# A change to a kernel

A Trainium2 kernel in raw Bass. Each change is traced through the code before it is run; then its result is given, and at the end why.

## The inputs

The reference program's inputs, by name, type and shape:

~~~text
L0_attn_a_x: float32 [4, 1024, 128]
L0_attn_a_wq: float32 [128, 128]
L0_attn_a_aq: float32 [16, 128]
L0_attn_a_bq: float32 [128, 16]
L0_attn_a_wk: float32 [128, 128]
L0_attn_a_ak: float32 [16, 128]
L0_attn_a_bk: float32 [128, 16]
L0_attn_a_wv: float32 [128, 128]
L0_attn_a_av: float32 [16, 128]
L0_attn_a_bv: float32 [128, 16]
L0_attn_a_wo: float32 [128, 128]
L0_attn_a_ao: float32 [16, 128]
L0_attn_a_bo: float32 [128, 16]
L0_attn_b_Wq: float32 [128, 128]
L0_attn_b_bq: float32 [128]
L0_attn_b_Wkd: float32 [128, 64]
L0_attn_b_bkd: float32 [64]
L0_attn_b_Wku: float32 [32, 256]
L0_attn_b_bku: float32 [256]
L0_attn_b_Wo: float32 [128, 128]
L0_attn_b_bo: float32 [128]
L0_ffn_router_w: float32 [8, 128]
L0_ffn_w1: float32 [8, 512, 128]
L0_ffn_w2: float32 [8, 128, 512]
~~~

## The kernel

This version passes the check below. Parts that the changes do not touch are left out, as marked.

~~~python
from contextlib import ExitStack
import concourse.bass as bass
from concourse import mybir
ALU = mybir.AluOpType
ACT = mybir.ActivationFunctionType
AX = mybir.AxisListType
F32 = mybir.dt.float32
BF16 = mybir.dt.bfloat16
U32 = mybir.dt.uint32
I32 = mybir.dt.int32
P = 128
D = 128
B = 4
S = 1024
NT = B * S
TILES = NT // P
H = 16
HD = D // H
EPS = 1e-5
NEG = -1e30
HG = 4
ROWG = 2
SLOTS = HG // ROWG
GROUPS = B * (H // HG)
QB = S // P
CH = 512
PARTS = 3
VW = 32
LARGE = [(0, 2), (1, 1), (2, 0), (0, 1), (1, 0), (0, 0)]
SMALL = [(1, 2), (2, 1), (2, 2)]
LROWS = len(LARGE) * HD
SROWS = len(SMALL) * HD
MROW = SROWS
AROWS = LROWS
E_N = 8
FF = 512
FC = FF // P
PAIRS = 2 * TILES
STEP = 8
UNROLL = 8
XTILES = -(-((PAIRS * P + E_N * (P - 1)) // P) // UNROLL) * UNROLL
UNITS = [(0, 0), (0, 3), (0, 2), (0, 1),
         (1, 0), (1, 1), (1, 2), (1, 3), (1, 7), (1, 6), (1, 5), (1, 4)]
NU = len(UNITS)
NDIAG = sum(j >= 4 * c for c, j in UNITS)
LAST = {c: max(u for u, (cc, _) in enumerate(UNITS) if cc == c) for c in (0, 1)}
LOW_KEYS_LAST = UNITS.index((1, 3))
PBUF = 4
LAG = 2
def unit_cols(u):
    c, j = UNITS[u]
    q0 = max(P * j, CH * c)
    return q0, CH * (c + 1) - q0
WAYS = 6
BY_DIAGONAL, BY_PAST = 3, 4
POSITIONS = (0, 2, 1, 3)
def max_steps():
    steps = []
    for half in range(2):
# ... lines 60 to 63 left out
        steps += [("diagonal", half, None, s) for s in range(SLOTS)]
    return steps
STEPS = max_steps()
BANKS = ROWG * len(STEPS)
LOW_STEPS = sum(half == 0 for _, half, _, _ in STEPS)
# ... lines 69 to 122 stand in the diff
class Norm:
    def __init__(self, nc, ctx, tag, x, xn, xnT, ident):
        sb = lambda n, s: ctx.enter_context(nc.sbuf_tensor(f"{tag}_{n}", s, F32))
        sem = lambda n: ctx.enter_context(nc.semaphore(f"{tag}_{n}"))
        self.nc, self.x, self.xn, self.xnT, self.ident = nc, x, xn, xnT, ident
        self.stats = sb("stats", [P, TILES, 6])
        self.mv = sb("mv", [P, TILES, 2])
        self.rstd = sb("rstd", [P, TILES])
        self.v, self.w = sb("v", [P, 4]), sb("w", [P, 4])
        self.bits = ctx.enter_context(nc.sbuf_tensor(f"{tag}_bits", [P, 4], I32))
        self.bank = [ctx.enter_context(nc.psum_tensor(f"{tag}_xT{i}", [P, CH], F32)) for i in range(2)]
        self.steps, self.xn_ready, self.xn_pool = sem("norm_steps"), sem("xn_ready"), sem("xn_pool")
        self.turned, self.copied = sem("turned"), sem("copied")
        self.sems = [self.steps, self.xn_ready, self.xn_pool, self.turned, self.copied]
    def normalise(self, dve, c, between=lambda i: None):
# ... lines 138 to 153 left out
        for i in range(NEWTON):
# ... lines 155 to 157 left out
            nc.vector.tensor_tensor(w, y, y, ALU.mult).then_inc(self.steps, 1)
            between(3 * i + 3)
            dve.wait_ge(self.steps, done + 1)
            nc.vector.scalar_tensor_tensor(out=w, in0=w, scalar=-0.5, in1=v, op0=ALU.mult,
                                           op1=ALU.mult).then_inc(self.steps, 1)
# ... lines 163 to 169 left out
    def scale(self, engine, c, tiles, done):
        for t in (4 * c + i for i in tiles):
            engine.tensor_scalar(self.xn[:, t, :], self.x[:, t, :], self.mv[:, t, 0:1], self.rstd[:, t:t + 1],
                                 ALU.subtract, ALU.mult).then_inc(done, 1)
# ... lines 174 to 179 left out
    def turn(self, pe, c):
        nc = self.nc
        self.wait_xn(pe, c + 1)
        if c >= 2:
            pe.wait_ge(self.copied, c - 1)
        for i in range(4):
            last = nc.tensor.transpose(self.bank[c % 2][:, i * P:(i + 1) * P], self.xn[:, 4 * c + i, :], self.ident[:])
        last.then_inc(self.turned, 1)
    def copy(self, act, c):
        act.wait_ge(self.turned, c + 1)
        self.nc.scalar.activation(self.xnT[:, c * CH:(c + 1) * CH], self.bank[c % 2][:], ACT.Copy).then_inc(self.copied, 1)
class Adder:
    def __init__(self, nc, ctx, tag, x, gate, y_dram, buffers):
        self.buffers = buffers
        sem = lambda n: ctx.enter_context(nc.semaphore(f"{tag}_{n}"))
        self.nc, self.x, self.gate, self.y_dram = nc, x, gate, y_dram
        self.y = [ctx.enter_context(nc.sbuf_tensor(f"{tag}_y{i}", [P, 2, 4, D], F32)) for i in range(self.buffers)]
        self.loaded = [sem(f"y_loaded{i}") for i in range(self.buffers)]
        self.scaled, self.first_added, self.added = sem("scaled"), sem("first_added"), sem("added")
        self.sems = [*self.loaded, self.scaled, self.first_added, self.added]
# ... lines 200 to 206 left out
    def scale(self, act, c):
        act.wait_ge(self.loaded[c % self.buffers], 32 * (c // self.buffers + 1))
        y = self.y[c % self.buffers]
        for i in range(4):
            self.nc.scalar.activation(y[:, 0, i, :], y[:, 0, i, :], ACT.Copy,
                                      scale=self.gate[:, 0, 4 * c + i:4 * c + i + 1]).then_inc(self.scaled, 1)
# ... lines 213 to 225 left out
    for row, parts in enumerate(products):
# ... lines 227 to 244 left out
def project(nc, tag, x, xn, xnT, ident, x_in, results, v_sb, k, loaded, wq, wk,
            wv, bq, bk, bv, latent, spent):
    N = NT // CH
    with ExitStack() as ctx:
        sb = lambda n, s, d: ctx.enter_context(nc.sbuf_tensor(f"{tag}_{n}", s, d))
        sem = lambda n: ctx.enter_context(nc.semaphore(f"{tag}_{n}"))
        ps = lambda n: [ctx.enter_context(nc.psum_tensor(f"{tag}_{n}{i}", [P, CH], F32)) for i in range(2)]
        qk_bank, v_bank, l_bank = ps("qk"), ps("v"), ps("l")
        parts = [sb(f"parts{i}", [P, PARTS, CH], BF16) for i in range(4)]
        rest = [sb(f"rest{i}", [P, CH], F32) for i in range(2)]
        gl = [sb(f"gl{i}", [64, CH], F32) for i in range(2)] if latent else None
        norm = Norm(nc, ctx, tag, x, xn, xnT, ident)
# ... lines 257 to 259 left out
        stored = [[sem(f"stored{s}_{i}") for i in range(2)] for s in range(2)]
# ... lines 261 to 387 left out
        def _(sp):
            for c in range(adder.buffers if adder else 0):
                adder.load(sp, c)
            for c in range(N):
                if c == 4:
                    for s in range(2):
                        for i in range(2):
                            sp.wait_ge(stored[s][i], 16 * STORES[s])
# ... lines 396 to 399 left out
                seq, half = divmod(c, S // CH)
                cols = slice(half * CH, (half + 1) * CH)
                for s, names in enumerate((("qL", "qS"), ("kL", "kS"))):
                    sp.wait_ge(third_done, 2 * c + s + 1)
                    for name, runs in zip(names, PLACES[s]):
                        for row, slot, n in runs:
                            sp.dma_start(k[name + "_dram"][seq, :, row:row + n, cols],
                                         parts[(2 * c + s) % 4][:, slot:slot + n, :]).then_inc(stored[s][c % 2], 16)
# ... lines 408 to 414 stand in the diff
    with ExitStack() as ctx:
        sb = lambda n, s, d: ctx.enter_context(nc.sbuf_tensor(f"{tag}_{n}", s, d))
        ps = lambda n, s: ctx.enter_context(nc.psum_tensor(f"{tag}_{n}", s, F32))
        sem = lambda n: ctx.enter_context(nc.semaphore(f"{tag}_{n}"))
        qL, qS, kL, kS, v = k["qL"], k["qS"], k["kL"], k["kS"], k["v"]
        prob = [sb(f"prob{i}", [P, HG, CH], F32) for i in range(PBUF)]
        ways = [sb(f"ways{i}", [P, ROWG, SLOTS, 4, WAYS], F32) for i in range(2)]
        mx = [sb(f"mx{i}", [P, ROWG, SLOTS * 4], F32) for i in range(2)]
        cut = [sb(f"cut{i}", [P, ROWG, PARTS, SLOTS * 4], BF16) for i in range(2)]
# ... lines 424 to 432 stand in the diff
        lo_loaded, hi_loaded = loaded
        v_set = sem("v_set")
        ring_ready, ring_free = sem("ring_ready"), sem("ring_free")
# ... lines 436 to 442 stand in the diff
            with eng.Fori(0, GROUPS // 2 - 1) as i:
                body(2 * i + 1, i, 1, False, False)
                body(2 * i + 2, i + 1, 0, False, False)
            body(GROUPS - 1, GROUPS // 2 - 1, 1, False, True)
        @block.sync
        def _(sp):
            def send(par, half):
                n = PARTS * SLOTS * 4
                for r in range(ROWG):
                    dst = qS[par][64 * r + MROW:64 * r + MROW + PARTS, half, :, :]
                    sp.dma_start(dst.rearrange("a s (i q) -> a (s i) q", q=P),
                                 mrow[half][n * r:n * (r + 1), :]).then_inc(m_loaded, 16)
            def load(g, par, half):
                load_group(nc, sp, k, loaded, g, par, half)
            load(1, 1, 0)
            load(1, 1, 1)
            sp.wait_ge(st_free, 1)
# ... lines 460 to 487 stand in the diff
        @block.gpsimd
        def _(pool):
# ... lines 490 to 496 stand in the diff
            def cut_max(n, half):
                parts = cut[half]
                pool.wait_ge(joined, n + 1)
                nc.gpsimd.tensor_tensor(parts[:, :, 0, :], mx[half][:], zero[:], ALU.add).then_inc(chain, 1)
                pool.wait_ge(chain, 3 * n + 1)
                nc.gpsimd.tensor_tensor(rest[:], mx[half][:], parts[:, :, 0, :], ALU.subtract).then_inc(chain, 1)
                pool.wait_ge(chain, 3 * n + 2)
                nc.gpsimd.tensor_tensor(parts[:, :, 1, :], rest[:], zero[:], ALU.add).then_inc(chain, 1)
                pool.wait_ge(chain, 3 * n + 3)
                nc.gpsimd.tensor_tensor(parts[:, :, 2, :], rest[:], parts[:, :, 1, :], ALU.subtract).then_inc(cut_done, 1)
            fill = pool.alloc_register(f"{tag}_fill")
            pool.reg_mov(fill, 0)
            nc.gpsimd.memset(zero[:], 0.0)
            values(0, 0)
# ... lines 511 to 517 stand in the diff
                            pool.wait_ge(pv_done, NU * g)
                        values(g + 1, 1 - par)
                    for what, x, y in ORDER[u]:
# ... lines 521 to 527 stand in the diff
                                                pattern=[[0, HG], [1, P]], channel_multiplier=-1
                                                ).then_inc(sel_done, 1)
# ... lines 530 to 552 stand in the diff
                        act.wait_ge(pv_done, NU * g + u - PBUF + 1)
                    for what, x, y in ORDER[u]:
                        if skipped((what, x, y), first, last):
                            continue
                        bank = (odd + at) % 2
                        if what == "scores":
                            act.wait_ge(st_ready, base + at + 1)
                            nc.scalar.activation(prob[u % PBUF][:, ROWG * x:ROWG * (x + 1), 0:n], st[bank][:, :, 0:n],
# ... lines 561 to 574 stand in the diff
            def maxima(par, step, at, bank):
                what, half, i, s = STEPS[step]
                q, kk, first = qL[par], kL[par], half * CH
                rows = [slice(64 * r, 64 * r + LROWS) for r in range(ROWG)]
                all64 = [slice(64 * r, 64 * r + 64) for r in range(ROWG)]
# ... lines 580 to 624 left out
            def st_wait(at):
                if not (isinstance(at, int) and at < 2):
                    pe.wait_ge(st_free, at - 1)
            def turn_max(n, half, at, bank):
                st_wait(at)
# ... lines 630 to 641 stand in the diff
                keys, queries = slice(j * P, (j + 1) * P), slice(q0 - c * CH, q0 - c * CH + n)
                st_wait(at)
                for r in range(ROWG):
                    rows = slice(64 * r, 64 * r + LROWS)
                    nc.tensor.matmul(st[bank][:, r, 0:n], kL[par][rows, s, keys], qL[par][rows, c, s, queries],
                                     start=True, stop=False, skip_group_check=True)
                for r in range(ROWG):
                    rows = slice(64 * r, 64 * r + AROWS)
                    last = nc.tensor.matmul(st[bank][:, r, 0:n], kS[par][rows, s, keys], qS[par][rows, c, s, queries],
                                            start=False, stop=True, skip_group_check=True)
                last.then_inc(st_ready, 1)
            def product(g, par, w, back, first, last):
                c, j = UNITS[w]
                q0, n = unit_cols(w)
                off = q0 - c * CH
                if w == 0:
                    pe.wait_ge(v_set, g + 1)
                if w in (0, LAST[0] + 1) and not (first and w == 0):
                    pe.wait_ge(o_copied, 2 * g + (w > 0))
# ... lines 661 to 670 stand in the diff
                                            skip_group_check=True)
                made.then_inc(pv_done, 1)
            pe.wait_ge(lo_loaded[0], NL)
            pe.wait_ge(hi_loaded[0], NL)
            for step in range(len(STEPS)):
                maxima(0, step, ROWG * step, ROWG * step % RING)
# ... lines 677 to 683 stand in the diff
                        if not last:
                            pe.wait_ge(lo_loaded[1 - par], NL * (nth + par + 1))
                    if u == LAST[0] + 1:
                        pe.wait_ge(m_loaded, NM * (2 * g + 2))
                    for what, x, y in ORDER[u]:
                        if skipped((what, x, y), first, last):
                            continue
                        bank = (odd + at) % 2
                        if what == "scores":
                            scores(par, u, x, base + at, bank)
                        elif what == "maxima":
                            if x == LOW_STEPS:
                                pe.wait_ge(hi_loaded[1 - par], NL * (nth + par + 1))
                            maxima(1 - par, x, BANKS * (g + 1) + ROWG * x, ROWG * x % RING)
                        elif what == "product":
                            back = u < LAG
                            if not (first and back):
# ... lines 701 to 713 stand in the diff
            def row_max(n, at, bank):
                what, half, i, s = STEPS[n // ROWG]
                r = n % ROWG
                dve.wait_ge(ring_ready, at + 1)
                to = ways[half]
                if what == "past":
                    dst, src = to[:, r, s, POSITIONS.index(i), BY_PAST:BY_PAST + 1], ring[bank][:]
                elif what == "across":
                    dst, src = to[:, r, :, POSITIONS.index(2), 0], ring[bank][:].rearrange("p (s k) -> p s k", s=SLOTS)
                else:
                    src = ring[bank][:].rearrange("p (t k) -> p t k", t=4)
                    if what == "diagonal":
                        dst = to[:, r, s, :, BY_DIAGONAL]
                    else:
                        last = POSITIONS.index(1) * WAYS + WAYS - 1
                        dst = to[:, r, s, :, :].rearrange("p i w -> p (i w)")[:, last:last + 4]
                nc.vector.tensor_reduce(dst, src, AX.X, ALU.max).then_inc(ring_free, 1)
            def join_max(half, seen):
                dve.wait_ge(ring_free, seen)
# ... lines 733 to 747 stand in the diff
            for n in range(BANKS):
                row_max(n, n, n % RING)
                if n == LOW_BANKS - 1:
# ... lines 751 to 814 stand in the diff
                    for i in range(4):
                        t = 4 * m + i
                        last = nc.tensor.matmul(logit_bank[m % 2][:, i, :], xnT[:, t * P:(t + 1) * P], router,
                                                start=True, stop=True)
# ... lines 819 to 839 stand in the diff
                if bo is not None and n < N:
                    for t in range(4 * n, 4 * n + 4):
# ... lines 842 to 847 stand in the diff
                if i == 0:
                    dve.wait_ge(logits_made, c + 1)
                    nc.vector.tensor_copy(logits[:, 4 * c:4 * c + 4, :], logit_bank[c % 2][:]).then_inc(logits_got, 1)
                elif i < 5:
                    t = 4 * c + i - 1
                    dve.wait_ge(logits_got, c + 1)
                    nc.vector.max(top[:, t, :], logits[:, t, :]).then_inc(tops, 1)
                elif i < 9:
                    t = 4 * c + i - 5
                    dve.wait_ge(tops, t + 1)
                    nc.vector.max_index(at[:, t, :], top[:, t, :], logits[:, t, :]).then_inc(at_done, 1)
            for n in range(N + LAGGING):
                if n < N:
                    dve.wait_ge(made, n + 1)
                    if bo is not None:
                        dve.wait_ge(biased, 4 * n + 4)
                    xs = x[:, 4 * n:4 * n + 4, :]
                    nc.vector.tensor_tensor(xs, o_bank[n % 2][:].rearrange("p (i d) -> p i d", d=D), xs,
                                            ALU.add).then_inc(added, 1)
                    dve.wait_ge(added, n + 1)
                    norm.normalise(dve, n, (lambda i: top_of(n - LAGGING, i)) if n >= LAGGING else (lambda i: None))
# ... lines 869 to 876 stand in the diff
                             xn[:, c * QB:(c + 1) * QB, :]).then_inc(xn_out, 16)
            sp.wait_ge(xn_out, 16 * B)
def route(nc, tag, top, at, k, gate, take, give, tile_expert):
    with ExitStack() as ctx:
        sb = lambda n, s, d=F32: ctx.enter_context(nc.sbuf_tensor(f"{tag}_{n}", s, d))
        ps = lambda n, s: ctx.enter_context(nc.psum_tensor(f"{tag}_{n}", s, F32))
        sem = lambda n: ctx.enter_context(nc.semaphore(f"{tag}_{n}"))
        before = ps("before", [P, E_N, PAIRS])
        total = ps("total", [P, E_N, PAIRS])
        inverse_parts = ps("inverse", [P, 2, XTILES])
# ... lines 887 to 894 left out
        ntile, end, shift = sb("ntile", [P, E_N]), sb("end", [P, E_N]), sb("shift", [P, E_N])
# ... lines 896 to 905 left out
        inverse = sb("inverse_sum", [P, XTILES])
        spare, pair0, wrap = sb("spare", [P, XTILES]), sb("pair0", [P, XTILES]), sb("wrap", [P, XTILES])
        exp_done, small = sem("exp_done"), sem("small")
        hot_done, counted = sem("hot_done"), sem("counted")
        placed = sem("placed")
        rows_hot, tiles_hot, mixed = sem("rows_hot"), sem("tiles_hot"), sem("mixed")
        token_id = sem("token_id")
        tile_id = [sem("tile_id_pool"), sem("tile_id_dve")]
# ... lines 914 to 1034 left out
    N = XTILES // UNROLL
    G0, P0 = 2 * N * turn_no, N * turn_no
    with ExitStack() as ctx:
        sb = lambda n, s, d=F32: ctx.enter_context(nc.sbuf_tensor(f"{tag}_{n}", s, d))
        sem = lambda n: ctx.enter_context(nc.semaphore(f"{tag}_{n}"))
        ps = lambda n: [ctx.enter_context(nc.psum_tensor(f"{tag}_{n}{i}", [P, CH], F32)) for i in range(2)]
        t_bank, h_bank, y_bank = ps("t"), ps("h"), ps("y")
# ... lines 1042 to 1048 left out
        indexed, turned, xT_ready, w_ready = sem("indexed"), sem("turned"), sem("xT_ready"), sem("w_ready")
# ... lines 1050 to 1098 left out
            def turn(j, r):
                t = UNROLL * j + r
                if not (isinstance(j, int) and t < 2):
                    pe.wait_ge(xT_ready, t - 1)
                pe.wait_ge(gathered[r % XB], 16 * (2 * j + r // XB + 1 + G0))
                nc.tensor.transpose(t_bank[r % 2][:, 0:P], xg[r % XB][:], ident[:]).then_inc(turned, 1)
# ... lines 1105 to 1178 left out
    N = TILES // 4
# ... lines 1180 to 1205 left out
def hybrid_block(nc, a, out):
    with ExitStack() as ctx:
        sb = lambda n, s, d=F32: ctx.enter_context(nc.sbuf_tensor(n, s, d))
        x = sb("x", [P, TILES, D])
        xn = sb("xn", [P, TILES, D])
        xnT = sb("xnT", [P, NT])
        ident = sb("ident", [P, P])
# ... lines 1213 to 1224 left out
        top, at = sb("top", [P, TILES, 8]), sb("at", [P, TILES, 8], U32)
# ... lines 1226 to 1230 left out
        router = sb("router", [P, E_N])
        wA = {n: sb(f"wA_{n}", [P, D]) for n in "qkvo"}
        lora_a = {n: sb(f"lora_a_{n}", [16, D]) for n in "qkvo"}
        lora_b = {n: sb(f"lora_b_{n}", [16, D]) for n in "qkvo"}
        b_wq, b_wo = sb("b_wq", [P, D]), sb("b_wo", [P, D])
        b_wkd, b_wku = sb("b_wkd", [P, 64]), sb("b_wku", [64, 2 * D])
        b_bq, b_bk, b_bkd = sb("b_bq", [P, 1]), sb("b_bk", [P, 1]), sb("b_bkd", [64, 1])
# ... lines 1238 to 1244 stand in the diff
        xn_dram = nc.dram_tensor("xn_rows", (NT, D), F32).ap()
        y_dram = nc.dram_tensor("expert_rows", (2 * NT + XTILES * P, D), F32).ap()
        x_in = [ctx.enter_context(nc.semaphore(f"x_in{c}")) for c in range(B)]
        loaded = [[[ctx.enter_context(nc.semaphore(f"loaded_{layer}{half}{par}")) for par in range(2)]
                   for half in range(2)] for layer in "ab"]
        later_in = ctx.enter_context(nc.semaphore("later_in"))
        bias = a["bku"]
        later = [(router[:], a["router"]), (b_wq[:], a["b_wq"]), (b_wo[:], a["b_wo"]),
                 (b_wkd[:], a["b_wkd"]), (b_wku[0:32, :], a["b_wku"]), (b_wku[32:64, :], a["b_wku"]),
                 (b_bq[:], a["bq"].unsqueeze(1)), (b_bk[:], bias[0:D].unsqueeze(1)),
                 (b_bkd[:], a["bkd"].unsqueeze(1)), (b_bv[:], bias[D:2 * D].partition_broadcast(P)),
                 (b_bo[:], a["bo"].partition_broadcast(P)), (w1[:], a["w1"]), (w2[:], a["w2"])]
        gathered = [ctx.enter_context(nc.semaphore(f"gathered{i}")) for i in range(4)]
        put = [ctx.enter_context(nc.semaphore(f"put{i}")) for i in range(UNROLL)]
        consts = {"ident": ident, "ident_bf": ident_bf, "mask": mask, "pick": pick, "earlier": earlier, "all_ones": all_ones,
# ... lines 1260 to 1265 stand in the diff
            w_in, c0, folded, lora_done = sem("w_in"), sem("c0"), sem("folded"), sem("lora_done")
            c1, padded = sem("c1"), sem("padded")
            spent = [w_in, c0, c1, padded, folded, lora_done]
            bank = c2.enter_context(nc.psum_tensor("fold", [P, 4, D], F32))
            block = c2.enter_context(nc.Block())
# ... lines 1271 to 1276 left out
            def _(act):
                for m in "qkvo":
                    for dst, src in ((wA[m], a["wT_" + m]), (lora_a[m], a["la_" + m]), (lora_b[m], a["lb_" + m])):
                        act.dma_start(dst[:], src).then_inc(w_in, 16)
            @block.gpsimd
            def _(pool):
# ... lines 1283 to 1303 left out
                nc.gpsimd.affine_select(out=pick[:, 0, 0:64], in_=pick[:, 0, 0:64], compare_op=ALU.not_equal, fill=1.0,
                                        base=0, pattern=[[-1, 64]], channel_multiplier=1).then_inc(c0, 1)
                pool.wait_ge(c0, 5)
                nc.gpsimd.affine_select(out=pick[:, 0, 0:64], in_=pick[:, 0, 0:64], compare_op=ALU.not_equal, fill=1.0,
                                        base=-64, pattern=[[-1, 64]], channel_multiplier=1).then_inc(c0, 1)
# ... lines 1309 to 1312 left out
                nc.gpsimd.tensor_copy(ident_bf[:], ident[:]).then_inc(c0, 1)
                nc.gpsimd.tensor_copy(count_up_bf[:], count_up[:]).then_inc(c0, 1)
                nc.gpsimd.tensor_copy(count_steps[:], count_up[:].unsqueeze(2).broadcast_to([P, P, STEP])).then_inc(c0, 1)
                for i in range(2):
                    nc.gpsimd.memset(v[i][:, :, :, HD:HD + 1], 1.0).then_inc(padded, 1)
                    nc.gpsimd.memset(v[i][:, :, :, HD + 1:VW], 0.0).then_inc(padded, 1)
# ... lines 1319 to 1325 left out
            def _(dve):
                for i in range(2):
                    nc.vector.memset(qS[i][:], 0.0).then_inc(padded, 1)
                    nc.vector.memset(kS[i][:], -1.0).then_inc(padded, 1)
                dve.wait_ge(lora_done, 1)
                for n, m in enumerate("qkvo"):
                    nc.vector.scalar_tensor_tensor(out=wA[m][:], in0=bank[:, n, :], scalar=1.0 / 16, in1=wA[m][:],
                                                   op0=ALU.mult, op1=ALU.add).then_inc(folded, 1)
# ... lines 1334 to 1348 stand in the diff
def kernel(**inputs):
    import numpy as np
    import concourse.bacc as bacc
    from concourse.bass_utils import run_bass_kernel_spmd
    def get(n):
# ... lines 1354 to 1361 left out
    arrays.update(
        w1=w1.transpose(2, 0, 1),
        w2=w2.reshape(w2.shape[0], w2.shape[1], 4, 128).transpose(3, 0, 2, 1),
        router=get("L0_ffn_router_w").T,
# ... lines 1366 to 1378 left out
~~~

## The check

Each version is built for the chip and then run in the instruction-level simulator with its race detector on. The run must end, and the outputs must be finite and agree with the reference within bounds. A version can fail by a data race, a semaphore race, a deadlock, NaN or inf, wrong values, a read of memory that it has not written, or a refusal by the build. The simulator fills memory that was never written with NaN and refuses most reads of bytes that still belong to an earlier tile.

## Change 1, to the kernel above

~~~diff
--- before.py
+++ after.py
@@ -69,54 +69,57 @@
 LOW_BANKS = ROWG * LOW_STEPS
 RING = 3
 assert BANKS % RING == 0
+BODY = (
+    "scores maxima scores product maxima",
+    "scores turn1 maxima product copy scores maxima",
+    "scores product maxima scores",
+    "scores maxima scores product",
+    "scores maxima scores product maxima",
+    "scores scores maxima product copy turn0 maxima",
+    "scores maxima scores product maxima",
+    "scores scores maxima product",
+    "scores maxima product scores",
+    "scores maxima product scores maxima",
+    "scores product scores maxima",
+    "scores scores maxima product",
+)
 def plan():
-    made = []
-    for u in range(NU):
-        w = (u - LAG) % NU
-        n, m = unit_cols(u)[1], unit_cols(w)[1]
-        first, product, second = ("scores", 0, 0), ("product", w, 0), ("scores", 1, 0)
-        items = [first, second, product]
-        for item in items:
-            made.append((u, item, n if item[0] == "scores" else 2 * m + 160))
-    total = sum(cost for *_, cost in made)
-    order, step, at = [[] for _ in range(NU)], 0, 0
-    for u, item, cost in made:
-        order[u].append(item)
-        if (u, item) == (1, ("scores", 0, 0)):
-            order[u].append(("turn", 1, 0))
-        at += cost
-        while step < len(STEPS) and at >= (step + 0.5) * 0.96 * total / len(STEPS) - cost / 2:
-            order[u].append(("maxima", step, 0))
-            step += 1
-            if at < (step + 0.5) * 0.96 * total / len(STEPS):
-                break
-    assert step == len(STEPS)
+    order, step = [], 0
+    for u, body in enumerate(BODY):
+        items, pair, w = [], 0, (u - LAG) % NU
+        for what in body.split():
+            if what == "scores":
+                items.append((what, pair, 0))
+                pair += 1
+            elif what == "maxima":
+                items.append((what, step, 0))
+                step += 1
+            elif what == "product":
+                items.append((what, w, 0))
+            elif what == "copy":
+                items.append((what, UNITS[w][0], int(u < LAG)))
+            else:
+                items.append(("turn", 1, 0) if what == "turn1" else ("turn", 0, 1))
+        order.append(items)
     order[0].append(("parts", 1, 0))
-    order[5].append(("parts", 0, 1))
-    order[6].append(("turn", 0, 1))
-    for c, back in ((1, 1), (0, 0)):
-        u = (LAST[c] + LAG) % NU
-        order[u].insert(1 + order[u].index(("product", LAST[c], 0)), ("copy", c, back))
-        order[u + 1].append(("out", c, back))
-        order[u + 2].append(("norm", c, back))
+    order[4].append(("parts", 0, 1))
     return order
 ORDER = plan()
-USES = ("scores", "turn", "out")
+assert sum(what == "maxima" for items in ORDER for what, *_ in items) == len(STEPS)
+USES = ("scores", "turn")
 def skipped(item, first, last):
     what, x, y = item
-    return (first and what in ("copy", "out", "norm") and y == 1) or (
+    return (first and what == "copy" and y == 1) or (
         last and (what == "maxima" or (what in ("parts", "turn") and y == 1)))
-def uses(first, last):
+def uses(last):
     return [(what, x if what != "scores" else (u, x)) for u, items in enumerate(ORDER) for what, x, y in items
-            if what in USES and not skipped((what, x, y), first, last)]
-PER_GROUP = len(uses(False, False))
-assert PER_GROUP % 2 == 0 and len(uses(True, False)) == PER_GROUP - 1
-def use_base(g, first):
-    return 1 if first else PER_GROUP * g
-def use_at(what, x, first, last):
-    return uses(first, last).index((what, x))
-def use_bank(what, x, first, last):
-    return (use_base(0, first) + use_at(what, x, first, last)) % 2
+            if what in USES and not skipped((what, x, y), False, last)]
+PER_GROUP = len(uses(False))
+assert PER_GROUP % 2 == 0
+def use_base(g):
+    return 1 + PER_GROUP * g
+def use_at(what, x, last):
+    return uses(last).index((what, x))
 NEWTON = 3
 POOL_TILES = 1
 NORM_STEPS = 11 + 3 * NEWTON
@@ -408,7 +411,42 @@
             for s in range(2):
                 for i in range(2):
                     sp.wait_ge(stored[s][i], 16 * STORES[s] * (N // 2))
-def attention(nc, tag, v_sb, ctx_sb, k, loaded, later, later_in, spent):
+class Results:
+    def __init__(self, nc, ctx, tag, k):
+        sem = lambda n: ctx.enter_context(nc.semaphore(f"{tag}_{n}"))
+        self.nc, self.o_dram, self.r_dram = nc, k["o_dram"], k["r_dram"]
+        self.cT, self.spread, self.sums, self.inverse = k["cT"], k["spread"], k["sums"], k["inverse"]
+        self.o_copied, self.stored, self.inverted = sem("o_copied"), sem("o_stored"), sem("inverted")
+        self.sums_in, self.inverse_out, self.rows_in = sem("sums_in"), sem("inverse_out"), sem("rows_in")
+        self.scaled = sem("o_scaled")
+    def store(self, sp, oT, g, c):
+        sp.wait_ge(self.o_copied, 2 * g + c + 1)
+        rows = oT[:].rearrange("(h w) q -> h w q", w=VW)[:, 0:HD + 1, :]
+        dst = bass.AP(self.o_dram.tensor, g * (HG * (HD + 1) * S) + c * CH, [[(HD + 1) * S, HG], [S, HD + 1], [1, CH]])
+        sp.dma_start(dst, rows).then_inc(self.stored, 16)
+    def fetch_sums(self, sp, b):
+        sp.wait_ge(self.stored, 16 * 2 * (H // HG) * (b + 1))
+        src = bass.AP(self.o_dram.tensor, (b * H * (HD + 1) + HD) * S, [[(HD + 1) * S, H], [P, S // P], [1, P]])
+        sp.dma_start(self.sums[:, b, :], src).then_inc(self.sums_in, 16)
+    def invert(self, dve, b):
+        dve.wait_ge(self.sums_in, 16 * (b + 1))
+        self.nc.vector.reciprocal(self.inverse[:, b, :], self.sums[:, b, :]).then_inc(self.inverted, 1)
+    def put_inverse(self, sp, b):
+        sp.wait_ge(self.inverted, b + 1)
+        sp.dma_start(bass.AP(self.r_dram.tensor, b * H * S, [[P, P], [1, P]]), self.inverse[:, b, :]
+                     ).then_inc(self.inverse_out, 16)
+    def fetch_rows(self, sp, b):
+        cols = slice(b * S, (b + 1) * S)
+        sp.dma_start(self.cT[:, cols], bass.AP(self.o_dram.tensor, b * H * (HD + 1) * S,
+                                               [[(HD + 1) * S, H], [S, HD], [1, S]])).then_inc(self.rows_in, 16)
+        sp.wait_ge(self.inverse_out, 16 * (b + 1))
+        sp.dma_start(self.spread[:, cols], bass.AP(self.r_dram.tensor, b * H * S, [[S, H], [0, HD], [1, S]])
+                     ).then_inc(self.rows_in, 16)
+    def scale(self, eng, engine, n):
+        eng.wait_ge(self.rows_in, 32 * (n // 2 + 1))
+        cols = slice(n * CH, (n + 1) * CH)
+        engine.tensor_tensor(self.cT[:, cols], self.cT[:, cols], self.spread[:, cols], ALU.mult).then_inc(self.scaled, 1)
+def attention(nc, tag, v_sb, results, k, loaded, later, later_in, spent):
     SCALE = float(HD) ** -0.5
     MPARTS = ROWG * PARTS * SLOTS * 4
     NM = ROWG * 16
@@ -424,9 +462,7 @@
         zero = sb("zero", [P, ROWG, SLOTS * 4], F32)
         rest = sb("rest", [P, ROWG, SLOTS * 4], F32)
         mrow = [sb(f"mrow{i}", [MPARTS, P], BF16) for i in range(2)]
-        oT = sb("oT", [P, CH], F32)
-        turned_o = [sb(f"turned_o{i}", [P, 4, HG, VW], F32) for i in range(2)]
-        rec = [sb(f"rec{i}", [P, 4, HG], F32) for i in range(2)]
+        oT = [sb(f"oT{i}", [P, CH], F32) for i in range(2)]
         st = [ps(f"st{i}", [P, ROWG, CH]) for i in range(2)]
         ring = [ps(f"ring{i}", [P, CH]) for i in range(RING)]
         pv = ps("pv", [P, CH])
@@ -436,7 +472,7 @@
         joined, chain, cut_done = sem("joined"), sem("chain"), sem("cut_done")
         ways_set, m_loaded = sem("ways_set"), sem("m_loaded")
         st_ready, st_free, sel_done, pv_done = sem("st_ready"), sem("st_free"), sem("sel_done"), sem("pv_done")
-        o_copied, rec_done, normed = sem("o_copied"), sem("rec_done"), sem("normed")
+        o_copied = results.o_copied
         block = ctx.enter_context(nc.Block())
         def groups(eng, body):
             body(0, 0, 0, True, False)
@@ -460,28 +496,37 @@
             send(0, 0)
             for dst, src in later:
                 sp.dma_start(dst, src).then_inc(later_in, 16)
-            def step(g, par, first, last):
-                base = use_base(g, first)
-                sp.wait_ge(st_free, base + use_at("turn", 1, first, last) + 1)
+            def step(g, par, first, last, half_done=lambda: None):
+                sp.wait_ge(st_free, use_base(g) + use_at("turn", 1, last) + 1)
                 send(par, 1)
-                if last:
-                    return
-                sp.wait_ge(st_free, base + use_at("turn", 0, first, last) + 1)
-                send(1 - par, 0)
+                if not first:
+                    results.store(sp, oT[1], g - 1, 1)
+                half_done()
+                results.store(sp, oT[0], g, 0)
+                if not last:
+                    sp.wait_ge(st_free, use_base(g) + use_at("turn", 0, last) + 1)
+                    send(1 - par, 0)
             def step_and_load(g, par, first):
                 step(g, par, first, False)
-                base = use_base(g, first)
-                sp.wait_ge(st_ready, base + use_at("scores", (LOW_KEYS_LAST, SLOTS - 1), first, False) + 1)
+                sp.wait_ge(st_ready, use_base(g) + use_at("scores", (LOW_KEYS_LAST, SLOTS - 1), False) + 1)
                 load(g + 2, par, 0)
-                sp.wait_ge(st_ready, base + use_at("scores", (NU - 1, SLOTS - 1), first, False) + 1)
+                sp.wait_ge(st_ready, use_base(g) + use_at("scores", (NU - 1, SLOTS - 1), False) + 1)
                 load(g + 2, par, 1)
+            def sums():
+                for b in range(B - 1):
+                    results.fetch_sums(sp, b)
             step_and_load(0, 0, True)
             with sp.Fori(0, GROUPS // 2 - 2) as i:
                 step_and_load(2 * i + 1, 1, False)
                 step_and_load(2 * i + 2, 0, False)
             step_and_load(GROUPS - 3, 1, False)
             step(GROUPS - 2, 0, False, False)
-            step(GROUPS - 1, 1, False, True)
+            step(GROUPS - 1, 1, False, True, sums)
+            for b in range(B - 1):
+                results.put_inverse(sp, b)
+            for b in range(B - 1):
+                results.fetch_rows(sp, b)
+            results.store(sp, oT[1], GROUPS - 1, 1)
             sp.wait_ge(m_loaded, 2 * GROUPS * NM)
             if later:
                 sp.wait_ge(later_in, 16 * len(later))
@@ -490,7 +535,7 @@
             for s in spent:
                 nc.gpsimd.sem_clear(s)
             spent[:] = [v_set, ring_ready, ring_free, joined, chain, cut_done, ways_set, m_loaded, st_ready, st_free,
-                        sel_done, pv_done, o_copied, rec_done, normed]
+                        sel_done, pv_done]
             def values(g, par):
                 nc.gpsimd.tensor_copy(v[par][:, :, :, 0:HD],
                                       v_sb[:, g, :, :].rearrange("p t (h d) -> p t h d", d=HD)).then_inc(v_set, 1)
@@ -511,7 +556,7 @@
             pool.wait_ge(v_set, 1)
             cut_max(0, 0)
             def body(g, nth, par, first, last):
-                base = use_base(g, first)
+                base = use_base(g)
                 for u, (c, j) in enumerate(UNITS):
                     if u == 6 and not last:
                         if not first:
@@ -521,7 +566,7 @@
                         if what == "parts" and not skipped((what, x, y), first, last):
                             cut_max(2 * (g + y) + x, x)
                     if j >= 4 * c:
-                        pool.wait_ge(st_free, base + use_at("scores", (u, SLOTS - 1), first, last) + 1)
+                        pool.wait_ge(st_free, base + use_at("scores", (u, SLOTS - 1), last) + 1)
                         pool.reg_mul(fill, fill, 2)
                         diag = prob[u % PBUF][:, :, 0:P]
                         nc.gpsimd.affine_select(out=diag, in_=diag, compare_op=ALU.is_ge, fill=fill, base=0,
@@ -530,23 +575,19 @@
             groups(pool, body)
         @block.scalar
         def _(act):
-            def copy_out(g, c):
+            def copy_out(g, c, first):
                 act.wait_ge(pv_done, NU * g + LAST[c] + 1)
-                nc.scalar.activation(oT[:], pv[:], ACT.Copy).then_inc(o_copied, 1)
+                if not first:
+                    act.wait_ge(results.stored, 16 * (2 * g + c - 1))
+                nc.scalar.activation(oT[c][:], pv[:], ACT.Copy).then_inc(o_copied, 1)
             def copy_max(n, half, at, bank):
                 act.wait_ge(st_ready, at + 1)
                 if not (isinstance(n, int) and n < 2):
                     act.wait_ge(m_loaded, NM * (n - 1))
                 nc.scalar.activation(mrow[half][:], st[bank][0:MPARTS, 0, 0:P], ACT.Copy).then_inc(st_free, 1)
-            def copy_turned(g, c, at, bank, early):
-                act.wait_ge(st_ready, at + 1)
-                if not early:
-                    act.wait_ge(normed, 2 * g + c - 1)
-                nc.scalar.activation(turned_o[c][:].rearrange("p i h w -> p (i h w)"), st[bank][:, 0, :],
-                                     ACT.Copy).then_inc(st_free, 1)
             copy_max(0, 0, 0, 0)
             def body(g, nth, par, first, last):
-                base, at, odd = use_base(g, first), 0, use_base(0, first) % 2
+                base, at, odd = use_base(g), 0, use_base(0) % 2
                 for u in range(NU):
                     _, n = unit_cols(u)
                     if not (first and u < PBUF):
@@ -561,14 +602,11 @@
                                                  ACT.Exp, scale=SCALE).then_inc(st_free, 1)
                         elif what == "turn":
                             copy_max(2 * (g + y) + x, x, base + at, bank)
-                        elif what == "out":
-                            copy_turned(g - y, x, base + at, bank, first)
                         elif what == "copy":
-                            copy_out(g - y, x)
+                            copy_out(g - y, x, first if x == 0 else nth == 0)
                         at += what in USES
                 if last:
-                    copy_out(g, 1)
-                    copy_turned(g, 1, base + at, (odd + at) % 2, False)
+                    copy_out(g, 1, False)
             groups(act, body)
         @block.tensor
         def _(pe):
@@ -630,12 +668,6 @@
                 pe.wait_ge(cut_done, n + 1)
                 nc.tensor.matmul(st[bank][0:MPARTS, 0, 0:P], cut[half][:].rearrange("p r a x -> p (r a x)"),
                                  k["ident_bf"][:], start=True, stop=True).then_inc(st_ready, 1)
-            def turn_out(g, c, at, bank):
-                st_wait(at)
-                pe.wait_ge(o_copied, 2 * g + c + 1)
-                for i in range(4):
-                    last = nc.tensor.transpose(st[bank][:, 0, i * P:(i + 1) * P], oT[:, i * P:(i + 1) * P], k["ident"][:])
-                last.then_inc(st_ready, 1)
             def scores(par, u, s, at, bank):
                 c, j = UNITS[u]
                 q0, n = unit_cols(u)
@@ -661,10 +693,8 @@
                 if j >= 4 * c:
                     d = sum(jj >= 4 * cc for cc, jj in UNITS[:w + 1])
                     pe.wait_ge(sel_done, NDIAG * g + d)
-                elif back:
-                    pe.wait_ge(st_free, use_base(g, False) + use_at("scores", (w, SLOTS - 1), False, False) + 1)
                 else:
-                    pe.wait_ge(st_free, use_base(g, first) + use_at("scores", (w, SLOTS - 1), first, last) + 1)
+                    pe.wait_ge(st_free, use_base(g) + use_at("scores", (w, SLOTS - 1), last and not back) + 1)
                 for h in range(HG):
                     made = nc.tensor.matmul(pv[VW * h:VW * (h + 1), off:off + n], v[par][:, j, h, :],
                                             prob[w % PBUF][:, h, 0:n], start=(j == 0), stop=True,
@@ -677,7 +707,7 @@
                 if step == LOW_STEPS + 3:
                     turn_max(0, 0, 0, 0)
             def body(g, nth, par, first, last):
-                base, at, odd = use_base(g, first), 0, use_base(0, first) % 2
+                base, at, odd = use_base(g), 0, use_base(0) % 2
                 for u, (c, j) in enumerate(UNITS):
                     if u == 0:
                         pe.wait_ge(m_loaded, NM * (2 * g + 1))
@@ -701,13 +731,10 @@
                                 product(g - back, (1 - par) if back else par, x, back, first, last)
                         elif what == "turn":
                             turn_max(2 * (g + y) + x, x, base + at, bank)
-                        elif what == "out":
-                            turn_out(g - y, x, base + at, bank)
                         at += what in USES
                 if last:
                     for w in range(NU - LAG, NU):
                         product(g, par, w, False, first, last)
-                    turn_out(g, 1, base + at, (odd + at) % 2)
             groups(pe, body)
         @block.vector
         def _(dve):
@@ -733,15 +760,6 @@
                 out = mx[half][:].rearrange("p r (s b a) -> p (r s) a b", s=SLOTS, a=2)
                 partial = ways[half][:].rearrange("p r s (a b) w -> p (r s) a b w", a=2)
                 nc.vector.tensor_reduce(out, partial, AX.X, ALU.max).then_inc(joined, 1)
-            def norm_out(g, c, at):
-                dve.wait_ge(st_free, at + 1)
-                o = turned_o[c]
-                nc.vector.reciprocal(rec[c][:], o[:, :, :, HD]).then_inc(rec_done, 1)
-                dve.wait_ge(rec_done, 2 * g + c + 1)
-                dst = ctx_sb[:, g, 4 * c:4 * c + 4, :]
-                nc.vector.tensor_tensor(dst.rearrange("p i (h d) -> p i h d", d=HD), o[:, :, :, 0:HD],
-                                        rec[c][:].unsqueeze(3).broadcast_to([P, 4, HG, HD]),
-                                        ALU.mult).then_inc(normed, 1)
             for half in range(2):
                 nc.vector.memset(ways[half][:], -3e38).then_inc(ways_set, 1)
             dve.wait_ge(ways_set, 2)
@@ -751,64 +769,51 @@
                     join_max(0, LOW_BANKS)
             join_max(1, BANKS)
             def body(g, nth, par, first, last):
-                base = use_base(g, first)
                 for u in range(NU):
                     for what, x, y in ORDER[u]:
-                        if skipped((what, x, y), first, last):
-                            continue
-                        if what == "maxima":
+                        if what == "maxima" and not last:
                             for n in range(ROWG * x, ROWG * (x + 1)):
                                 row_max(n, BANKS * (g + 1) + n, n % RING)
                                 if n == LOW_BANKS - 1:
                                     join_max(0, BANKS * (g + 1) + LOW_BANKS)
                                 elif n == BANKS - 1:
                                     join_max(1, BANKS * (g + 2))
-                        elif what == "norm":
-                            norm_out(g - y, x, base + use_at("out", x, first, last))
                 if last:
-                    norm_out(g, 1, base + len(uses(first, last)))
+                    for b in range(B - 1):
+                        results.invert(dve, b)
+                    for n in range(2 * (B - 1)):
+                        results.scale(dve, nc.vector, n)
             groups(dve, body)
-def close_attention(nc, tag, ctx_sb, x, xn, xnT, xn_dram, wo, bo, router, top, at, ident):
+def close_attention(nc, tag, results, x, xn, xnT, xn_dram, wo, bo, router, top, at, ident):
     N = TILES // 4
     with ExitStack() as ctx:
         sem = lambda n: ctx.enter_context(nc.semaphore(f"{tag}_{n}"))
         ps = lambda n: [ctx.enter_context(nc.psum_tensor(f"{tag}_{n}{i}", [P, CH], F32)) for i in range(2)]
-        t_bank, o_bank = ps("t"), ps("o")
-        cT = [ctx.enter_context(nc.sbuf_tensor(f"{tag}_cT{i}", [P, CH], F32)) for i in range(2)]
-        rows = [ctx.enter_context(nc.sbuf_tensor(f"{tag}_rows{i}", [P, 4, D], F32)) for i in range(2)]
+        o_bank = ps("o")
         logit_bank = [ctx.enter_context(nc.psum_tensor(f"{tag}_logits{i}", [P, 4, E_N], F32)) for i in range(2)]
         logits = ctx.enter_context(nc.sbuf_tensor(f"{tag}_logits", [P, TILES, E_N], F32))
         norm = Norm(nc, ctx, tag, x, xn, xnT, ident)
-        gathered = sem("gathered")
-        turned, copied, made, added, biased = sem("ctx_turned"), sem("ctx_copied"), sem("made"), sem("added"), sem("biased")
+        made, added, biased = sem("made"), sem("added"), sem("biased")
         logits_made, logits_got, tops, at_done, xn_out = (sem("logits_made"), sem("logits_got"), sem("tops"),
                                                           sem("at_done"), sem("xn_out"))
         block = ctx.enter_context(nc.Block())
         LAGGING = 2
         @block.tensor
         def _(pe):
-            for n in range(N + 3):
+            for n in range(N + 2):
                 if n < N:
-                    pe.wait_ge(gathered, n + 1)
+                    pe.wait_ge(results.scaled, n + 1)
                     if n >= 2:
-                        pe.wait_ge(copied, n - 1)
+                        pe.wait_ge(added, n - 1)
                     for i in range(4):
-                        last = nc.tensor.transpose(t_bank[n % 2][:, i * P:(i + 1) * P], rows[n % 2][:, i, :],
-                                                   ident[:])
-                    last.then_inc(turned, 1)
-                if 0 <= n - 1 < N:
-                    m = n - 1
-                    pe.wait_ge(copied, m + 1)
-                    if m >= 2:
-                        pe.wait_ge(added, m - 1)
-                    for i in range(4):
-                        last = nc.tensor.matmul(o_bank[m % 2][:, i * P:(i + 1) * P], cT[m % 2][:, i * P:(i + 1) * P],
+                        t = 4 * n + i
+                        last = nc.tensor.matmul(o_bank[n % 2][:, i * P:(i + 1) * P], results.cT[:, t * P:(t + 1) * P],
                                                 wo, start=True, stop=True)
                     last.then_inc(made, 1)
+                if 0 <= n - 1 < N:
+                    norm.turn(pe, n - 1)
                 if 0 <= n - 2 < N:
-                    norm.turn(pe, n - 2)
-                if 0 <= n - 3 < N:
-                    m = n - 3
+                    m = n - 2
                     pe.wait_ge(norm.copied, m + 1)
                     if m >= 2:
                         pe.wait_ge(logits_got, m - 1)
@@ -819,21 +824,8 @@
                     last.then_inc(logits_made, 1)
         @block.scalar
         def _(act):
-            for n in range(N + 2):
-                if n < N:
-                    if n >= 2:
-                        act.wait_ge(turned, n - 1)
-                    seq, half = divmod(n, S // CH)
-                    groups = ctx_sb[:, seq * (H // HG):(seq + 1) * (H // HG), 4 * half:4 * half + 4, :]
-                    nc.scalar.activation(rows[n % 2][:].rearrange("p k (g w) -> p k g w", w=HG * HD),
-                                         groups.rearrange("p g k w -> p k g w"), ACT.Copy).then_inc(gathered, 1)
-                if 0 <= n - 2 < N:
-                    norm.copy(act, n - 2)
-                if n < N:
-                    act.wait_ge(turned, n + 1)
-                    if n >= 2:
-                        act.wait_ge(made, n - 1)
-                    nc.scalar.activation(cT[n % 2][:], t_bank[n % 2][:], ACT.Copy).then_inc(copied, 1)
+            for n in range(N):
+                norm.copy(act, n)
         @block.gpsimd
         def _(pool):
             for n in range(N + 1):
@@ -842,6 +834,9 @@
                         nc.gpsimd.tensor_tensor(x[:, t, :], x[:, t, :], bo[:], ALU.add).then_inc(biased, 1)
                 if n >= 1:
                     norm.help(pool, n - 1)
+                if n == 3:
+                    for last in (N - 2, N - 1):
+                        results.scale(pool, nc.gpsimd, last)
         @block.vector
         def _(dve):
             def top_of(c, i):
@@ -869,8 +864,13 @@
                 else:
                     for i in range(9):
                         top_of(n - LAGGING, i)
+                if n == 1:
+                    results.invert(dve, B - 1)
         @block.sync
         def _(sp):
+            results.fetch_sums(sp, B - 1)
+            results.put_inverse(sp, B - 1)
+            results.fetch_rows(sp, B - 1)
             for c in range(B):
                 norm.wait_xn(sp, 2 * (c + 1))
                 sp.dma_start(xn_dram[c * S:(c + 1) * S, :].rearrange("(t p) d -> p t d", p=P),
@@ -1238,7 +1238,9 @@
         b_bv, b_bo = sb("b_bv", [P, D]), sb("b_bo", [P, D])
         large = {n: nc.dram_tensor(f"{n}_parts", (B, D, len(LARGE), S), BF16).ap() for n in ("qL", "kL")}
         small = {n: nc.dram_tensor(f"{n}_parts", (B, D, len(SMALL), S), BF16).ap() for n in ("qS", "kS")}
-        by_group = xnT[:].rearrange("p (g t w) -> p g t w", g=GROUPS, t=QB)
+        o_dram = nc.dram_tensor("attention_rows", (GROUPS, HG, HD + 1, S), F32).ap()
+        r_dram = nc.dram_tensor("attention_sums", (B, H, S), F32).ap()
+        sums, inverse = sb("sums", [P, B, P]), sb("inverse", [P, B, P])
         qL, qS = ([sb(f"{n}{i}", [P, 2, SLOTS, CH], BF16) for i in range(2)] for n in ("qL", "qS"))
         kL, kS = ([sb(f"{n}{i}", [P, SLOTS, S], BF16) for i in range(2)] for n in ("kL", "kS"))
         v = [sb(f"v{i}", [P, QB, HG, VW]) for i in range(2)]
@@ -1260,6 +1262,9 @@
                   "count_up": count_up, "by_tile": by_tile, "count_up_bf": count_up_bf,
                   "count_steps": count_steps, "token_no": token_no, "spare_row": spare_row,
                   "ones_row": ones_row, "qL": qL, "qS": qS, "kL": kL, "kS": kS, "v": v}
+        consts.update(o_dram=o_dram, r_dram=r_dram, sums=sums, inverse=inverse, cT=xnT[:],
+                      spread=xn[:].rearrange("p t d -> p (t d)"))
+        results = [Results(nc, ctx, layer, consts) for layer in "ab"]
         consts.update({n + "_dram": d for n, d in (*large.items(), *small.items())})
         with ExitStack() as c2:
             sem = lambda n: c2.enter_context(nc.semaphore(n))
@@ -1334,15 +1339,15 @@
         with nc.sbuf_tensor("v_sb", [P, GROUPS, QB, HG * HD], F32) as v_sb:
             project(nc, "pa", x, xn, xnT, ident, x_in, None, v_sb, consts, loaded[0],
                     wA["q"][:], wA["k"][:], wA["v"][:], None, None, None, None, spent)
-            attention(nc, "aa", v_sb, by_group, consts, loaded[0], later, later_in, spent)
-        close_attention(nc, "oa", by_group, x, xn, xnT, xn_dram, wA["o"][:], None, router[:], top, at, ident)
+            attention(nc, "aa", v_sb, results[0], consts, loaded[0], later, later_in, spent)
+        close_attention(nc, "oa", results[0], x, xn, xnT, xn_dram, wA["o"][:], None, router[:], top, at, ident)
         route(nc, "ra", top, at, consts, gate, take, give, tile_expert)
         experts(nc, "ea", xn_dram, y_dram, take, give, tile_expert, w1, w2, ident, gathered, put, 0)
         with nc.sbuf_tensor("v_sb2", [P, GROUPS, QB, HG * HD], F32) as v_sb:
             project(nc, "pb", x, xn, xnT, ident, None, (gate, y_dram), v_sb, consts, loaded[1],
                     b_wq[:], b_wku[:, 0:D], b_wku[:, D:2 * D], b_bq[:, 0:1], b_bk[:, 0:1], b_bv, {"wkd": b_wkd, "bkd": b_bkd}, spent)
-            attention(nc, "ab", v_sb, by_group, consts, loaded[1], [], later_in, spent)
-        close_attention(nc, "ob", by_group, x, xn, xnT, xn_dram, b_wo[:], b_bo, router[:], top, at, ident)
+            attention(nc, "ab", v_sb, results[1], consts, loaded[1], [], later_in, spent)
+        close_attention(nc, "ob", results[1], x, xn, xnT, xn_dram, b_wo[:], b_bo, router[:], top, at, ident)
         route(nc, "rb", top, at, consts, gate, take, give, tile_expert)
         experts(nc, "eb", xn_dram, y_dram, take, give, tile_expert, w1, w2, ident, gathered, put, 1)
         close(nc, x, gate, y_dram, out)
~~~

### Trace

1. Hunks in order.
- `BODY`, `plan`, `uses`, `use_base`: hand-written order; the `out` and `norm` items go.
- `Results`: semaphores `o_copied`, `stored`, `inverted`, `sums_in`, `inverse_out`, `rows_in`, `scaled`; DRAM `o_dram`, `r_dram`.
- `attention`: `oT` becomes two buffers; `turned_o`, `rec`, `rec_done`, `normed` go.
- SP: stores of `oT`, then `fetch_sums`, `put_inverse`, `fetch_rows`.
- ACT: `copy_out` waits on `stored`. PE: `turn_out` goes. DVE: `norm_out` goes; `invert` and `scale` appear at the end.
- `close_attention`: `t_bank`, `rows`, `cT` copies go; PE waits on `results.scaled`; Pool scales chunks 6 and 7; SP fetches batch 3.
- Top: `cT=xnT[:]`, `spread` over `xn`, `sums` and `inverse` [128, 4, 128].

2. Bank parity. Each of the 12 units has two `scores`, so 24; `turn1` and `turn0` make 26, which is even. `turn_max(0, 0, 0, 0)` is use 0, so `use_base(g)` = 1 + 26g. In group 0 the first scores use position 1, bank 1 (`odd` = 1). Group 1 starts at 27, bank 1. The last group lacks only turn 0, and its positions come from `uses(True)`. Back products (w = 10, 11) are diagonal units and wait on `sel_done`. Parity is consistent.

3. `maxima` counts per unit: 2,2,1,1,2,2,2,1,1,2,1,1 = 18. The build asserts equality with `len(STEPS)`; lines 60 to 63 are left out, so that number cannot be checked here. BANKS would be 36, divisible by `RING` = 3, as required.

4. Accumulator `pv`. Product w = LAST[0] = 3 is in u = 5, with `copy` after it; w = 11 is in u = 1, with `copy` after it. PE waits `o_copied` 2g before w = 0 and 2g+1 before w = 4. ACT waits `NU * g + LAST[c] + 1`. The bank is guarded both ways.

5. Does a skipped wait in `copy_out` expose `oT`? Copy 0 of group 0 has `first`. Copy of (0, 1) happens in group 1 with `g - y` = 0 and wait value 16·(0+1−1) = 0, harmless whether or not `nth == 0` is evaluated as true. Copy k in general waits 16(k−1), meant as "stores 0..k−2 are complete", which is what reuse of `oT[c]` needs.

6. Is that count unambiguous? Store k is issued by SP after only `sp.wait_ge(self.o_copied, k + 1)`. Copy k waited for 16(k−1), hence stores up to k−2. Store k−1 may still be in flight when store k is issued. Take k = 2: copy 2 (group 1, half 0) waits 16 for store 0. Store 1 needs only copy 1, whose wait was 0, and SP issues it in step 1 with no wait on `stored`. So no wait on `stored` orders stores 0 and 1, and the count does not tell them apart: were two stores outstanding together, `stored` >= 16 could be filled by, for instance, 15 increments of one and 1 of the other. The Trainium skill's DMA page says exactly this: a DMA's increments come from up to 16 engines independently, and two in-flight DMAs on one semaphore let the wait pass before the first has landed. The SP queue order alone does not make one store's increments land before those of the next.

7. Does another wait separate stores 0 and 1? In step 1 SP waits for `st_free` of turn 1 and then calls `send`. `st_free` comes from ACT, whose copy 1 did not wait for store 0; the `m_loaded` waits concern other DMAs. Loads use their own semaphores. No printed line waits on `stored` between them.

8. Compare `m_loaded`: PE waits NM(2g+1) before turn 1 and NM(2g+2) at u = 4 before turn 0 at u = 5, so each send starts after the previous send is complete. The new `stored` has no such link.

9. `sums()`: three `fetch_sums` run at g = 15. Their waits of 128, 256 and 384 on `stored` are already met when copy 29 has waited for 448, so nothing separates the three DMAs. All increment `sums_in`. DVE's `invert(0)` waits 16, which increments of batches 1 and 2 can supply; it then reads `sums[:, 0, :]` perhaps before it lands. This pattern is close in time and quite plain. `put_inverse` gives three increments of `inverse_out` the same way, against `wait_ge(16 * (b + 1))`, followed by a DRAM read of `r_dram`.

10. `fetch_rows` for b = 0, 1, 2 issues six DMAs on `rows_in`. `scale` for n = 0 waits 32, although rows of b = 1 may already be in flight. After `fetch_rows(0)` SP waits only on `inverse_out`. Same ambiguity, over `xnT` and `xn`.

11. Deadlock at the tail? SP's `fetch_sums` needs stores 0..23, all issued. `inverted` comes from DVE, which has no maxima in the last group. `store(oT[1], 15, 1)` comes after `fetch_rows`, and copy 31 needs only stores 0..29. In the close part, DVE inverts batch 3 at n == 1; Pool's n == 3 trip has helped chunk 2, and PE needs `scaled` 7 only at chunk 6. No cycle appears.

12. Layout. `sums` partition is 8·head + block; `put_inverse` writes it at p·128, which is head·S + block·128. Batch slices agree. `xn` and `xnT` chunks are rewritten by the norm only after `made`/`added` of that chunk, hence after `scaled`. These close.

13. Operand of `store`: `oT[:].rearrange("(h w) q -> h w q", w=VW)[:, 0:HD + 1, :]` has dim 0 stepping 32 partitions and dim 1 stepping one partition. The skill's DMA rules say a later dim stepping whole partitions builds but mis-addresses on the chip: w = 1 would read past the 2 KiB row in partition 32h. Whether the simulator follows the chip or the flat reading is not stated. Under the chip reading, this is a second fault, giving foreign bytes or an out-of-range read.

14. Ranking. The ambiguous waits on `stored`, then `sums_in`, `inverse_out` and `rows_in`, exist on every schedule as missing orderings and rest on plain lines. The store's access pattern depends on the simulator's model. The forecast is a reported semaphore race, first at `stored` or `sums_in`; wrong data from step 13 is the alternative.

Verdict before the run: it fails with a semaphore race (chance of passing: 22 in 100).

### Result

The version was refused by the build.

~~~text
AssertionError: Cannot rearrange SBTensorHandle or PSumTensorHandle across different partitions
  line 518, in _: step_and_load(0, 0, True)
  line 510, in step_and_load: step(g, par, first, False)
  line 505, in step: results.store(sp, oT[0], g, 0)
  line 424, in store: rows = oT[:].rearrange("(h w) q -> h w q", w=VW)[:, 0:HD + 1, :]
~~~

## Trying a fix

Step 13 found it: the rearrange at line 424, reached through line 505, splits `oT`'s partitions, which the build refuses. Storing all 128 rows needs no split. Steps 6 to 10 also stand; each DMA must wait for its semaphore's earlier ones. `nth == 0` compares a loop value.

~~~diff
--- before.py
+++ after.py
@@ -422,10 +422,13 @@
     def store(self, sp, oT, g, c):
         sp.wait_ge(self.o_copied, 2 * g + c + 1)
-        rows = oT[:].rearrange("(h w) q -> h w q", w=VW)[:, 0:HD + 1, :]
-        dst = bass.AP(self.o_dram.tensor, g * (HG * (HD + 1) * S) + c * CH, [[(HD + 1) * S, HG], [S, HD + 1], [1, CH]])
-        sp.dma_start(dst, rows).then_inc(self.stored, 16)
+        if not (isinstance(g, int) and g + c == 0):
+            sp.wait_ge(self.stored, 16 * (2 * g + c))
+        dst = bass.AP(self.o_dram.tensor, g * (HG * VW * S) + c * CH, [[S, P], [1, CH]])
+        sp.dma_start(dst, oT[:]).then_inc(self.stored, 16)
     def fetch_sums(self, sp, b):
         sp.wait_ge(self.stored, 16 * 2 * (H // HG) * (b + 1))
-        src = bass.AP(self.o_dram.tensor, (b * H * (HD + 1) + HD) * S, [[(HD + 1) * S, H], [P, S // P], [1, P]])
+        if b:
+            sp.wait_ge(self.sums_in, 16 * b)
+        src = bass.AP(self.o_dram.tensor, (b * H * VW + HD) * S, [[VW * S, H], [P, S // P], [1, P]])
         sp.dma_start(self.sums[:, b, :], src).then_inc(self.sums_in, 16)
     def invert(self, dve, b):
@@ -434,10 +437,14 @@
     def put_inverse(self, sp, b):
         sp.wait_ge(self.inverted, b + 1)
+        if b:
+            sp.wait_ge(self.inverse_out, 16 * b)
         sp.dma_start(bass.AP(self.r_dram.tensor, b * H * S, [[P, P], [1, P]]), self.inverse[:, b, :]
                      ).then_inc(self.inverse_out, 16)
     def fetch_rows(self, sp, b):
         cols = slice(b * S, (b + 1) * S)
-        sp.dma_start(self.cT[:, cols], bass.AP(self.o_dram.tensor, b * H * (HD + 1) * S,
-                                               [[(HD + 1) * S, H], [S, HD], [1, S]])).then_inc(self.rows_in, 16)
+        if b:
+            sp.wait_ge(self.rows_in, 32 * b)
+        sp.dma_start(self.cT[:, cols], bass.AP(self.o_dram.tensor, b * H * VW * S,
+                                               [[VW * S, H], [S, HD], [1, S]])).then_inc(self.rows_in, 16)
         sp.wait_ge(self.inverse_out, 16 * (b + 1))
         sp.dma_start(self.spread[:, cols], bass.AP(self.r_dram.tensor, b * H * S, [[S, H], [0, HD], [1, S]])
@@ -604,5 +611,5 @@
                             copy_max(2 * (g + y) + x, x, base + at, bank)
                         elif what == "copy":
-                            copy_out(g - y, x, first if x == 0 else nth == 0)
+                            copy_out(g - y, x, first)
                         at += what in USES
                 if last:
@@ -1239,5 +1246,5 @@
         large = {n: nc.dram_tensor(f"{n}_parts", (B, D, len(LARGE), S), BF16).ap() for n in ("qL", "kL")}
         small = {n: nc.dram_tensor(f"{n}_parts", (B, D, len(SMALL), S), BF16).ap() for n in ("qS", "kS")}
-        o_dram = nc.dram_tensor("attention_rows", (GROUPS, HG, HD + 1, S), F32).ap()
+        o_dram = nc.dram_tensor("attention_rows", (GROUPS, HG, VW, S), F32).ap()
         r_dram = nc.dram_tensor("attention_sums", (B, H, S), F32).ap()
         sums, inverse = sb("sums", [P, B, P]), sb("inverse", [P, B, P])
~~~

The store now reads `oT` with dim 0 as its only partition step, and `o_dram` keeps 32 rows per head, which both fetches step over. The padding rows come from the zero columns of `v`. Each new SP wait concerns DMAs already issued, so it adds no cycle. Left over are builder rules on `bass.AP` with loop values, SBUF and semaphore totals, and faults in left-out lines that the refusal hid. On balance a pass is somewhat likelier than not. Chance of passing: 57 in 100.

The patched version passed the check.

The run confirms that the build takes the store of all 128 rows of `oT` and that the outputs agree; the patched version was not run on a chip. The patch cures the fault for the check. The added SP waits and the `copy_out` edit were not tested alone, and the waits give up overlap among stores and fetches. "each DMA must wait" is false: the two `rows_in` DMAs of one batch may still overlap, and `scale` counts both.

## Why change 1 failed

The deciding rule comes from the message: the build lets no `rearrange` of an SBUF or PSUM handle split its partition dimension, here 4 heads of 32 rows, and it objects while the sync block is traced, before any simulation. Before the change no DMA read `oT`. TensorE transposed it whole, and the rearranges on the way, such as `"p i h w -> p (i h w)"`, left `p` alone.

On a chip. The build refuses this version, so no program exists and nothing reaches a chip.

The trace in hindsight. Step 13 quoted the right line and saw the partition split, but took it as building and only mis-addressing; step 14 then ranked it below the semaphores. The Trainium skill's DMA rules do say that an SBUF view like `(k p) f -> p k f` builds, runs and mis-addresses; this builder refuses the rearrange itself. A refusal by the build comes before any race can be detected. The printed kernel's SBUF and PSUM rearranges, such as `"p (t k) -> p t k"`, leave the leading dimension whole, while the DRAM view `"(t p) d -> p t d"` split it. That contrast was a hint.

The ambiguous waits of steps 6, 9 and 10 were never simulated in their original form, so no run shows a report on them. By the rule for such waits they were open: the later increments were ordered neither after the wait nor after the increments that it counted. The patched version orders them after the counted ones.

Step 5 considered the skipped wait for the copy of (0, 1) alone. Inside the `Fori` loop the body is traced once with `nth` = `i`, so if `nth == 0` came out true there, the wait on `stored` would be missing from the `copy_out` of half 1 in every pass of that body. The patched version passes plain `first` instead.

To carry over. When a change adds a `rearrange` of an SBUF or PSUM buffer, for a DMA or for an engine, check whether it splits the leading partition dimension, and rank that build refusal above any race. For a store to DRAM, all the rows can be stored and the wanted ones selected on the DRAM side instead.
